# A change to a kernel

A Trainium2 kernel in raw Bass. Each change is traced through the code before it is run; then its result is given, and at the end why.

## The inputs

The reference program's inputs, by name, type and shape:

~~~text
L0_attn_x: float32 [8, 512, 128]
L0_attn_Wq: float32 [128, 128]
L0_attn_bq: float32 [128]
L0_attn_Wk: float32 [128, 128]
L0_attn_bk: float32 [128]
L0_attn_Wv: float32 [128, 128]
L0_attn_bv: float32 [128]
L0_attn_Wo: float32 [128, 128]
L0_attn_bo: float32 [128]
L0_attn_Wq_lsr: float32 [16, 8, 32]
L0_attn_Wk_lsr: float32 [16, 8, 32]
L0_ffn_ln_w: float32 [128]
L0_ffn_ln_b: float32 [128]
L0_ffn_router_w: float32 [128, 8]
L0_ffn_gate_w: float32 [8, 128, 256]
L0_ffn_up_w: float32 [8, 128, 256]
L0_ffn_down_w: float32 [8, 256, 128]
L0_ffn_sh_gate: float32 [128, 256]
L0_ffn_sh_up: float32 [128, 256]
L0_ffn_sh_down: float32 [256, 128]
L0_c: float32 [8, 128]
L0_wmod: float32 [128, 768]
L1_attn_Wk: float32 [128, 128]
L1_attn_Wv: float32 [128, 128]
L1_attn_Wr: float32 [128, 128]
L1_attn_Wo: float32 [128, 128]
L1_attn_time_decay: float32 [128]
L1_attn_time_first: float32 [128]
L1_attn_time_mix_key: float32 [128]
L1_attn_time_mix_value: float32 [128]
L1_attn_time_mix_receptance: float32 [128]
L1_ffn_Win: float32 [128, 64]
L1_ffn_bin_: float32 [64]
L1_ffn_W1: float32 [64, 16]
L1_ffn_b1: float32 [64, 16]
L1_ffn_W2: float32 [64, 16]
L1_ffn_b2: float32 [64]
L1_ffn_Wout: float32 [64, 128]
L1_ffn_bout: float32 [128]
L1_c: float32 [8, 128]
L1_wmod: float32 [128, 768]
~~~

## The kernel

This version passes the check below. Parts that the changes do not touch are left out, as marked.

~~~python
from contextlib import ExitStack
import concourse.bass as bass
from concourse import mybir
F32 = mybir.dt.float32
BF16 = mybir.dt.bfloat16
ALU = mybir.AluOpType
ACT = mybir.ActivationFunctionType
AX_X = mybir.AxisListType.X
P = 128
D = 128
B, T = 8, 512
NB = T // P
H, DH, RANK = 16, 8, 32
HG = 4
NG = H // HG
# ... lines 16 to 18 left out
E, HID = 8, 256
HC = HID // P
M, INNER = 64, 16
HP = INNER // 2
EPS = 1e-5
NEG = -1.0e30
# ... lines 25 to 30 stand in the diff
        eng.wait_ge(sem, value)
def wait_apart(eng, sem, value, passed):
    if isinstance(value, int):
        wait(eng, sem, value)
    else:
        eng.wait_ge(sem, value)
        eng.sem_inc(passed, 1)
# ... lines 38 to 40 left out
def build(nc, ctx, a, out):
    def sb(name, shape, dt=F32, c=ctx):
        return c.enter_context(nc.sbuf_tensor(name, shape, dt))
    def sem(name):
        return ctx.enter_context(nc.semaphore(name))
    ps = ctx.enter_context(nc.psum_tensor("ps", [P, 8, 512], F32))
    xT = sb("xT", [D, B, T])
    ident = sb("ident", [P, P])
    identb = sb("identb", [P, P], BF16)
    neghalf = sb("neghalf", [P, NB])
    one_col = sb("one_col", [P, 1])
    mod = [sb(f"mod{l}", [D, 6, B]) for l in range(2)]
# ... lines 53 to 55 left out
    def col(name):
        i = NAMES.index(name)
        return vec[:, i:i + 1]
# ... lines 59 to 63 left out
    gu_w = sb("gu_w", [D, E, 2 * HID])
    down_w = sb("down_w", [P, E, HC, D])
    shg_w = sb("shg_w", [D, HID])
    shu_w = sb("shu_w", [D, HID])
    shd_w = sb("shd_w", [P, HC, D])
    router_w = sb("router_w", [D, E])
    Wmix = sb("Wmix", [D, 6, D])
    WoR = sb("WoR", [D, D])
    Win2 = sb("Win2", [D, 2, M])
    Wc = sb("Wc", [P, HP, D])
    w1p = sb("w1p", [P, HP])
    b1p = sb("b1p", [P, HP])
    setup(nc, a, sb, sem, ps, xT, ident, identb, neghalf, one_col, mod, col, WqP, WkP, WvT, WoT, gab,
          gu_w, down_w, shg_w, shu_w, shd_w, router_w, Wmix, WoR, Win2, Wc, w1p, b1p)
# ... lines 78 to 89 stand in the diff
        def sb(name, shape, dt=F32):
            return sb0(name, shape, dt, c)
        raw = sb("raw", [P, 4, D])
# ... lines 93 to 110 left out
        consts_ready, turned, folded, copied = sem("consts_ready"), sem("turned"), sem("folded"), sem("copied")
# ... lines 112 to 123 left out
        for q in range(2):
            half = slice(M * q, M * (q + 1))
# ... lines 126 to 213 left out
                dve.tensor_tensor(col("cst"), col("bout"), ps[:, 0, 302:303], ALU.add)
# ... lines 215 to 225 left out
                dve.tensor_scalar(col("ntd"), col("ntd"), -1.0, None, ALU.mult)
# ... lines 227 to 267 left out
def attention(nc, a, sb, sem, ps, xT, ident, identb, neghalf, mod, col, WqP, WkP, WvT, WoT, gab):
    x_in = [sb(f"x_in{p}", [P, NB, D]) for p in range(2)]
    xn = sb("xn", [P, NB, D])
    hT = sb("hT", [D, T])
    mv = sb("mv_a", [P, NB, 2])
    stats = sb("stats_a", [P, NB, 6])
    rstd = sb("rstd_a", [P, NB])
# ... lines 275 to 279 left out
    V = [sb(f"V{p}", [P, NB, D]) for p in range(2)]
# ... lines 281 to 290 left out
    PR = sb("PR", [P, HG, 1280])
# ... lines 292 to 295 left out
    SEG = {0: (0, 512), 1: (512, 384), 3: (896, 128), 2: (1024, 256)}
# ... lines 297 to 300 left out
    init_done, mask_done = sem("init_done"), sem("mask_done")
    stats_chain, pool_chain, xn_ready = sem("stats_chain"), sem("pool_chain"), sem("xn_ready")
# ... lines 303 to 309 left out
    ynt_filled, ynt_ready, o_filled, x_done = sem("ynt_filled"), sem("ynt_ready"), sem("o_filled"), sem("x_done")
    INIT = 10
    RING = 2
    passed = sem("a_passed")
# ... lines 314 to 322 left out
    N1, N2 = len(UNITS1), len(UNITS2)
# ... lines 324 to 328 left out
    with nc.Block() as block:
# ... lines 330 to 380 left out
            def rstd_of(b):
                wait_apart(pool, stats_chain, 2 * NB * (b + 1), passed)
                pool.tensor_scalar(rstd[:], mv[:, :, 1], EPS, None, ALU.add).then_inc(pool_chain, 1)
                pool.wait_ge(pool_chain, 2 * b + 1)
                pool.tensor_tensor(rstd[:], rstd[:], neghalf[:], ALU.pow).then_inc(pool_chain, 1)
# ... lines 386 to 540 left out
            def one(b):
                return slice(b, b + 1) if isinstance(b, int) else bass.ds(b, 1)
# ... lines 543 to 607 left out
        def _(dve):
# ... lines 609 to 620 left out
            def norm_stats(b, par):
                dve.wait_ge(x_loaded, 16 * (b + 1))
                for n in range(NB):
                    dve.bn_stats(stats[:, n, :], x_in[par][:, n, :]).then_inc(stats_chain, 1)
                dve.wait_ge(stats_chain, 2 * NB * b + NB)
                wait(dve, pool_chain, 2 * b)
                wait_apart(dve, xn_ready, b, passed)
                for n in range(NB):
                    dve.bn_aggr(mv[:, n, :], stats[:, n, :]).then_inc(stats_chain, 1)
            def normalize(b, par):
                dve.wait_ge(pool_chain, 2 * b + 2)
                dve.wait_ge(stats_chain, 2 * NB * (b + 1))
                wait(dve, ht_filled, b)
                for n in range(NB):
                    last = dve.tensor_scalar(xn[:, n, :], x_in[par][:, n, :], mv[:, n, 0:1], rstd[:, n:n + 1],
                                             ALU.subtract, ALU.mult)
                last.then_inc(xn_ready, 1)
# ... lines 638 to 673 left out
            def divide(b):
                dve.wait_ge(yt_filled, b + 1)
                turned = ps[:, 0:NG, :].rearrange("p g (n h r) -> p g n h r", n=NB, h=HG)
# ... lines 677 to 681 left out
                for n in range(NB):
                    dve.tensor_tensor(yn[:, n, :, :].rearrange("p (g h) d -> p g h d", g=NG), turned[:, :, n, :, 0:DH],
                                      rec[:, :, n, :].unsqueeze(3).to_broadcast([P, NG, HG, DH]),
                                      ALU.mult).then_inc(yn_ready, 1)
            def add_output(b):
                dve.wait_ge(o_filled, b + 1)
                one = slice(b, b + 1) if isinstance(b, int) else bass.ds(b, 1)
                dve.scalar_tensor_tensor(xT[:, b, :], Y, mod[:, GATE, one], xT[:, b, :],
                                         ALU.mult, ALU.add).then_inc(x_done, 1)
# ... lines 691 to 696 left out
            def sequence(b, par, nxt, nxt2):
# ... lines 698 to 703 left out
                if nxt2:
                    normalize(b + 2, par)
                add_output(b)
                if nxt2:
                    split(b + 2, par)
            with dve.Fori(0, B // 2 - 1) as i:
                for par in range(2):
# ... lines 711 to 725 stand in the diff
    xn = [sb(f"xnm{k}", [P, NB, D]) for k in range(2)]
# ... lines 727 to 733 stand in the diff
    count_i = sb("count_i", [P, BLOCKS, E], mybir.dt.int32)
    prio = sb("prio", [P, BLOCKS, E])
    steps_P = sb("steps_P", [P, E, BLOCKS])
    tile_no = sb("tile_no", [P, TILES, E - 1])
    before = sb("before", [P, P])
    ones = sb("ones_m", [P, P])
    top, topkey, th_top = sb("top", [P, BLOCKS]), sb("topkey", [P, BLOCKS]), sb("th_top", [P, BLOCKS])
# ... lines 741 to 743 left out
    none = sb("none_m", [P, E * BLOCKS])
    sums = sb("sums", [P, E * BLOCKS + 1])
    count = sb("count", [P, E])
    over = sb("over", [P, E, BLOCKS])
    etiles = sb("etiles", [P, E])
    first = sb("first", [P, E + 1])
# ... lines 750 to 756 stand in the diff
    th = [sb(f"thm{c}", [P, T]) for c in range(HC)]
    sil = [sb(f"sil{c}", [P, T]) for c in range(HC)]
    hid = [sb(f"hid{p}", [P, HC, T]) for p in range(2)]
    tin = [sb(f"tin{k}", [P, ROW]) for k in range(GROUP)]
    tn = [sb(f"tn{p}", [D, P]) for p in range(2)]
    tth = [sb(f"tth{p}", [P, HID]) for p in range(2)]
    tsil = [sb(f"tsil{p}", [P, HID]) for p in range(2)]
# ... lines 764 to 771 stand in the diff
    G, U, OUT = [ps[:, 0, :], ps[:, 1, :]], [ps[:, 2, :], ps[:, 3, :]], ps[:, 7, :]
    TIN, TGU = [ps[:, 5, 0:P], ps[:, 6, 0:P]], [ps[:, 0, :], ps[:, 1, :]]
    THT, TY = [ps[:, 2, 0:HID], ps[:, 3, 0:HID]], [ps[:, 4, 0:D], ps[:, 7, 0:D]]
    consts, zero_ready, zeroed = sem("m_consts"), sem("m_zero_ready"), sem("m_zeroed")
    init_dve = sem("m_init_dve")
    xc_ready, h_ready, h_kept, n_ready = sem("m_xc_ready"), sem("m_h_ready"), sem("m_h_kept"), sem("m_n_ready")
    n_kept, rows_kept, logits_filled = sem("m_n_kept"), sem("m_rows_kept"), sem("m_logits")
    tokens_filled = [sem(f"m_tokens{k}") for k in range(2)]
    turned = [sem(f"m_turned{k}") for k in range(2)]
    stats_chain = [sem(f"m_stats{k}") for k in range(2)]
    rstd_chain = [sem(f"m_rstd{k}") for k in range(2)]
    xn_ready = [sem(f"m_xn{k}") for k in range(2)]
    route, th_ready, counted, scattered = sem("m_route"), sem("m_th_top"), sem("m_counted"), sem("m_scattered")
    gu_filled, tanh_ready, silu_ready, hid_ready = sem("m_gu"), sem("m_tanh"), sem("m_silu"), sem("m_hid")
    down_done, shared_added = sem("m_down"), sem("m_shared_added")
    t_loaded = [sem(f"m_t_loaded{k}") for k in range(GROUP)]
# ... lines 788 to 795 stand in the diff
    def one(b):
        return slice(b, b + 1) if isinstance(b, int) else bass.ds(b, 1)
    def blocks(b):
        return slice(NB * b, NB * (b + 1)) if isinstance(b, int) else bass.ds(NB * b, NB)
    def late(b, n):
        return not isinstance(b, int) or b >= n
# ... lines 802 to 825 left out
    with nc.Block() as block:
        @block.sync
        def _(sp):
# ... lines 829 to 832 left out
            def store(t, k):
                half = (k // 2) % 2
                wait_apart(sp, t_out, t + 2, passed)
                if isinstance(t, int):
                    dst = sorted_out[t * P:(t + 2) * P, :]
                else:
                    dst = sorted_out[bass.ds(t * P, 2 * P), :]
                sp.dma_start(dst.rearrange("(n p) f -> p n f", p=P), tout[half][:]).then_inc(t_stored[half], 16)
            def step(t, k):
                if late(t, GROUP):
                    wait_apart(sp, t_hid, t - GROUP + 1, passed)
                src = sorted_in[t * P:(t + 1) * P, :] if isinstance(t, int) else sorted_in[bass.ds(t * P, P), :]
                sp.dma_start(tin[k][:], src).then_inc(t_loaded[k], 16)
                if k % 2 and late(t, GROUP + 1):
                    store(t - GROUP - 1, k - 1)
# ... lines 848 to 858 left out
        def _(pool):
# ... lines 860 to 867 left out
            def rstd_of(k, b):
                pool.wait_ge(stats_chain[k], 2 * NB * (b + 1))
                if late(b, 1):
                    wait_apart(pool, xn_ready[k], b, passed)
                pool.tensor_scalar(rstd[k][:], mv[k][:, :, 1], EPS, None, ALU.add).then_inc(rstd_chain[k], 1)
                pool.wait_ge(rstd_chain[k], 2 * b + 1)
                pool.tensor_tensor(rstd[k][:], rstd[k][:], neghalf[:], ALU.pow).then_inc(rstd_chain[k], 1)
            def step(s, par, do_first, do_second):
                if do_first:
                    rstd_of(0, s + 1)
                if do_second:
                    rstd_of(1, s)
                    wait_apart(pool, xn_ready[1], s + 1, passed)
                    pool.tensor_copy(rows[:, blocks(s), 0:D], xn[1][:]).then_inc(rows_kept, 1)
                    wait_apart(pool, n_ready, s + 1, passed)
                    pool.tensor_copy(nall[:, s, :], nT[par][:]).then_inc(n_kept, 1)
# ... lines 884 to 892 left out
            pool.iota(count_t, pattern=[[1, TILES], [0, E - 1]], base=0, channel_multiplier=0).then_inc(consts, 1)
# ... lines 894 to 896 left out
            norm_steps(pool, lambda s, par, f, g: step(s, par, f, g) if not (isinstance(s, int) and s < 0) else None)
            pool.wait_ge(zeroed, 16 * (TILES // ZT))
            pool.wait_ge(route, ROWS_READY)
# ... lines 900 to 914 stand in the diff
            def turn(bank, src, signal):
                for n in range(NB):
                    last = pe.transpose(bank[:, cols(n)], src(n), ident[:])
                last.then_inc(signal, 1)
            def step(s, par, do_first, do_second):
                new = 1 - par
                if do_first:
                    pe.wait_ge(xc_ready, s + 2)
                    wait(pe, xn_ready[0], s + 1)
                    turn(PA, lambda n: xc[new][:, cols(n)], tokens_filled[0])
                if do_second:
                    pe.wait_ge(h_ready, s + 1)
                    wait(pe, xn_ready[1], s)
                    turn(PC, lambda n: hT[par][:, cols(n)], tokens_filled[1])
                if do_first:
                    pe.wait_ge(xn_ready[0], s + 2)
                    wait(pe, h_ready, s + 1)
                    turn(PB, lambda n: xn[0][:, n, :], turned[0])
                if do_second:
                    pe.wait_ge(xn_ready[1], s + 1)
                    wait(pe, n_ready, s)
# ... lines 936 to 1005 left out
            def group(i, first_group, last_group):
# ... lines 1007 to 1009 left out
                for k in range(GROUP):
                    if not (last_group and k >= GROUP - 2):
                        n = (k + 2) % GROUP
                        if not isinstance(t, int):
                            pe.wait_ge(t_loaded[n], 16 * (i + 1 + (k + 2) // GROUP))
# ... lines 1015 to 1018 left out
                    if not (first_group and k == 0):
                        down(t + k - 1, (k - 1) % GROUP, experts[k - 1 - lo])
                if last_group:
                    down(t + GROUP - 1, GROUP - 1, experts[GROUP - 1 - lo])
            group(0, True, False)
# ... lines 1024 to 1039 stand in the diff
                if late(b, 2):
                    act.wait_ge(tokens_filled[0], b - 1)
                act.activation(xc[par][:], xT[:, b, :], ACT.Copy).then_inc(xc_ready, 1)
            def step(s, par, do_first, do_second):
                new = 1 - par
                if do_first:
                    if late(s, 1):
                        act.wait_ge(tokens_filled[1], s)
                    act.wait_ge(turned[0], s + 2)
                    if late(s, 1):
                        act.wait_ge(h_kept, s)
                    act.activation(hT[new][:], PB, ACT.Identity, bias=mod[:, FIRST + SHIFT, one(s + 1)],
                                   scale=mod[:, FIRST + SCALE1, one(s + 1)]).then_inc(h_ready, 1)
                if do_second:
# ... lines 1054 to 1056 left out
                    act.wait_ge(turned[1], s + 1)
                    act.activation(nT[par][:], PD, ACT.Identity, bias=col("ln_b"), scale=col("ln_w")).then_inc(n_ready, 1)
                if do_first:
                    act.wait_ge(h_ready, s + 2)
                    act.activation(hall[:, s + 1, :], hT[new][:], ACT.Copy).then_inc(h_kept, 1)
# ... lines 1062 to 1104 left out
        def _(dve):
            done = [0]
            def link(ins):
                ins.then_inc(route, 1)
                done[0] += 1
                dve.wait_ge(route, done[0])
            def norm_stats(k, b):
                dve.wait_ge(tokens_filled[k], b + 1)
                bank = (PA, PC)[k]
                for m in range(NB):
                    dve.bn_stats(stats[k][:, m, :], bank[:, m * P:(m + 1) * P]).then_inc(stats_chain[k], 1)
                dve.wait_ge(stats_chain[k], 2 * NB * b + NB)
                wait(dve, rstd_chain[k], 2 * b)
                wait_apart(dve, xn_ready[k], b, passed)
                for m in range(NB):
                    dve.bn_aggr(mv[k][:, m, :], stats[k][:, m, :]).then_inc(stats_chain[k], 1)
            def normalize(k, b):
                bank = (PA, PC)[k]
                dve.wait_ge(rstd_chain[k], 2 * b + 2)
                dve.wait_ge(stats_chain[k], 2 * NB * (b + 1))
                wait(dve, turned[k], b)
                if k == 1:
                    wait(dve, rows_kept, b)
                for m in range(NB):
                    last = dve.tensor_scalar(xn[k][:, m, :], bank[:, m * P:(m + 1) * P], mv[k][:, m, 0:1],
                                             rstd[k][:, m:m + 1], ALU.subtract, ALU.mult)
                last.then_inc(xn_ready[k], 1)
            def step(s, par, do_first, do_second):
                if do_first:
                    norm_stats(0, s + 1)
                if do_second:
                    norm_stats(1, s)
                if do_first:
                    normalize(0, s + 1)
                if do_second:
                    normalize(1, s)
# ... lines 1141 to 1178 left out
            def shared(b, par, do_up, do_down):
# ... lines 1180 to 1187 left out
                if do_down:
                    dve.wait_ge(down_done, b)
                    dve.tensor_tensor(hall[:, b - 1, :], hall[:, b - 1, :], OUT, ALU.add).then_inc(shared_added, 1)
            dve.wait_ge(h_kept, B)
            shared_steps(dve, shared)
            def hidden(t, k):
                two = k % 2
                dve.wait_ge(t_th, t + 1)
                dve.scalar_tensor_tensor(tsil[two][:], tth[two][:], 1.0, TGU[two][:, 0:HID], ALU.add,
                                         ALU.mult).then_inc(t_sil, 1)
# ... lines 1198 to 1200 left out
                dve.scalar_tensor_tensor(thid[two][:], tsil[two][:], tin[k][:, D + 1:D + 2], TGU[two][:, HID:],
                                         ALU.mult, ALU.mult).then_inc(t_hid, 1)
            def output(t, k, i):
                half, two = (k // 2) % 2, k % 2
                dve.wait_ge(t_down, t + 1)
                if two == 0 and late(t, 4):
                    dve.wait_ge(t_stored[half], 16 * (GROUP // 4 * i + k // 4))
                dve.tensor_copy(tout[half][:, two, :], TY[two]).then_inc(t_out, 1)
            def tile(t, k, i):
                if not (isinstance(t, int) and t + 1 >= TILES):
                    hidden(t + 1, (k + 1) % GROUP)
                if late(t, 1):
                    output(t - 1, (k - 1) % GROUP, i)
# ... lines 1214 to 1239 stand in the diff
    den = sb("den", [D, T + 1])
    arg = sb("arg", [D, 4, T])
    ex = sb("ex", [D, 4, T])
    mo = sb("mo", [D, T])
    e2v = sb("e2v", [D, T])
    n1, n2 = sb("n1", [D, T]), sb("n2", [D, T])
    d1 = sb("d1", [D, T])
    numer, denom, recd = sb("numer", [D, T]), sb("denom", [D, T]), sb("recd", [D, T])
# ... lines 1248 to 1261 stand in the diff
    xn_ready = [sem(f"t_xn{k}") for k in range(2)]
    h_ready = [sem(f"t_h{k}") for k in range(2)]
    kvr_filled, th_ready, scan_chain, ex_ready = sem("t_kvr"), sem("t_thr"), sem("t_chain"), sem("t_ex")
    pool_done, y_ready, o_filled, xm_ready = sem("t_pool"), sem("t_y"), sem("t_o"), sem("t_xm")
# ... lines 1266 to 1488 stand in the diff
        "L0_attn_Wo", "L0_attn_bo", "L0_attn_Wq_lsr", "L0_attn_Wk_lsr", "L0_ffn_ln_w", "L0_ffn_ln_b",
        "L0_ffn_router_w", "L0_ffn_gate_w", "L0_ffn_up_w", "L0_ffn_down_w", "L0_ffn_sh_gate",
        "L0_ffn_sh_up", "L0_ffn_sh_down", "L0_c", "L0_wmod", "L1_attn_Wk", "L1_attn_Wv", "L1_attn_Wr",
# ... lines 1492 to 1509 left out
~~~

## The check

Each version is built for the chip and then run in the instruction-level simulator with its race detector on. The run must end, and the outputs must be finite and agree with the reference within bounds. A version can fail by a data race, a semaphore race, a deadlock, NaN or inf, wrong values, a read of memory that it has not written, or a refusal by the build. The simulator fills memory that was never written with NaN and refuses most reads of bytes that still belong to an earlier tile. The race detector takes semaphore waits and drains, with what follows from them, as order. Queue order serves between TensorE's matmuls and transposes, except in the row-tile case below; on another engine it does not order a compute instruction's write after an earlier compute instruction's read, whatever the distance. It also counts as data races, when nothing orders them, two engines on one PSUM bank and 32-partition quadrant, reads included; two matmuls from different row tiles of one tiling mode into one bank and quadrant; and two Pool instructions in which different Q7 cores both read or both write the same 16 partitions, the cores being counted from each operand's start partition. A wait on an engine's compute instruction covers its earlier compute instructions. Most reads of SBUF or PSUM bytes last written under another tensor's name are refused, padding included.

## Change 1, to the kernel above

~~~diff
--- before.py
+++ after.py
@@ -25,6 +25,9 @@
 SCALE = 1.0 / RANK ** 0.5
 TINY_MX = -1.0e38
 GATE_MIN = 0.25
+BLOCKS = B * NB
+GROUP = 8
+TILES = GROUP * (-(-(BLOCKS + E - 1) // GROUP))
 SHIFT, SCALE1, GATE = 0, 1, 2
 def wait(eng, sem, value):
     if not (isinstance(value, int) and value <= 0):
@@ -78,12 +81,15 @@
     with ExitStack() as c:
         attention(nc, a, lambda n, s, dt=F32: sb(n, s, dt, c), sem, ps, xT, ident, identb, neghalf,
                   mod[0], col, WqP, WkP, WvT, WoT, gab)
+    hall = sb("hall", [D, B, T])
+    pos_i = sb("pos_i", [P, BLOCKS], mybir.dt.int32)
+    sorted_out = nc.dram_tensor("sorted_out", (TILES * P, D), F32, kind="Internal").ap()
     with ExitStack() as c:
         moe(nc, lambda n, s, dt=F32: sb(n, s, dt, c), sem, ps, xT, ident, neghalf, mod[0], col,
-            gu_w, down_w, shg_w, shu_w, shd_w, router_w)
+            gu_w, down_w, shg_w, shu_w, shd_w, router_w, hall, pos_i, sorted_out)
     with ExitStack() as c:
-        mixing(nc, out, lambda n, s, dt=F32: sb(n, s, dt, c), sem, ps, xT, ident, neghalf, mod[1],
-               col, Wmix, WoR, Win2, Wc, w1p, b1p)
+        mixing(nc, out, lambda n, s, dt=F32: sb(n, s, dt, c), sem, ps, xT, ident, neghalf, mod[0],
+               mod[1], col, Wmix, WoR, Win2, Wc, w1p, b1p, hall, pos_i, sorted_out)
 def setup(nc, a, sb0, sem, ps, xT, ident, identb, neghalf, one_col, mod, col, WqP, WkP, WvT, WoT, gab,
           gu_w, down_w, shg_w, shu_w, shd_w, router_w, Wmix, WoR, Win2, Wc, w1p, b1p):
     with ExitStack() as c:
@@ -711,15 +717,12 @@
                     sequence(2 * i + par, par, True, True)
             sequence(B - 2, 0, True, False)
             sequence(B - 1, 1, False, False)
-def moe(nc, sb, sem, ps, xT, ident, neghalf, mod, col, gu_w, down_w, shg_w, shu_w, shd_w, router_w):
+def moe(nc, sb, sem, ps, xT, ident, neghalf, mod, col, gu_w, down_w, shg_w, shu_w, shd_w, router_w,
+        hall, pos_i, sorted_out):
     FIRST = 3
-    BLOCKS = B * NB
-    GROUP = 8
-    TILES = GROUP * (-(-(BLOCKS + E - 1) // GROUP))
     ROW = D + 4
     ZT = 10
     sorted_in = nc.dram_tensor("sorted_in", (TILES * P, ROW), F32, kind="Internal").ap()
-    sorted_out = nc.dram_tensor("sorted_out", (TILES * P, D), F32, kind="Internal").ap()
     xc = [sb(f"xc{p}", [D, T]) for p in range(2)]
     hT = [sb(f"hTm{p}", [D, T]) for p in range(2)]
     nT = [sb(f"nTm{p}", [D, T]) for p in range(2)]
@@ -727,7 +730,6 @@
     stats = [sb(f"stats_m{k}", [P, NB, 6]) for k in range(2)]
     mv = [sb(f"mv_m{k}", [P, NB, 2]) for k in range(2)]
     rstd = [sb(f"rstd_m{k}", [P, NB]) for k in range(2)]
-    hall = sb("hall", [D, B, T])
     nall = sb("nall", [D, B, T])
     rows = sb("rows", [P, BLOCKS, ROW])
     zeros = sb("zeros_m", [P, ZT, ROW])
@@ -750,7 +752,6 @@
     shift = sb("shift", [P, E])
     place = sb("place", [P, BLOCKS, E])
     pos = sb("pos", [P, BLOCKS])
-    pos_i = sb("pos_i", [P, BLOCKS], mybir.dt.int32)
     later = sb("later", [P, TILES, E - 1])
     expert = sb("expert", [P, TILES])
     expert_i = sb("expert_i", [P, TILES], mybir.dt.int32)
@@ -764,8 +765,6 @@
     thid = [sb(f"thid{p}", [P, HID]) for p in range(2)]
     thT = [sb(f"thT{p}", [P, HC, P]) for p in range(2)]
     tout = [sb(f"tout{p}", [P, 2, D]) for p in range(2)]
-    back = [sb(f"back{p}", [P, NB, D]) for p in range(2)]
-    total = sb("total", [D, T])
     PA, PB, PC, PD = (ps[:, k, :] for k in range(4))
     LOG = ps[:, 4, 0:BLOCKS * E].rearrange("p (n e) -> p n e", e=E)
     RANKS, TOTALS = ps[:, 5, 0:BLOCKS * E], ps[:, 6, 0:BLOCKS * E]
@@ -788,8 +787,6 @@
     t_stored = [sem(f"m_t_stored{p}") for p in range(2)]
     t_in, t_n, t_gu, t_th, t_sil, t_hid = (sem(f"m_t_{k}") for k in ("in", "n", "gu", "th", "sil", "hid"))
     t_turned, t_hT, t_down, t_out = (sem(f"m_t_{k}") for k in ("turned", "hT", "down", "out"))
-    fetched = [sem(f"m_fetched{p}") for p in range(2)]
-    back_turned, total_ready, x_done = sem("m_back_turned"), sem("m_total"), sem("m_x_done")
     passed = sem("m_passed")
     CONSTS = 11
     TOP_READY, HERE_READY, ROWS_READY, EXPERTS_READY = 1, 5, 19, 22
@@ -900,15 +897,6 @@
             for n in range(BLOCKS):
                 pool.indirect_dma_start(sorted_in, bass.IndirectOffsetOnAxis(pos_i[:, n:n + 1], 0),
                                         rows[:, n, :], None).then_inc(scattered, 16)
-            for half in range(2):
-                pool.wait_ge(t_stored[half], 16 * (TILES // 4))
-            for b in range(B):
-                if b >= 2:
-                    pool.wait_ge(back_turned, b - 1)
-                for n in range(NB):
-                    pool.indirect_dma_start(back[b % 2][:, n, :], None, sorted_out,
-                                            bass.IndirectOffsetOnAxis(pos_i[:, NB * b + n:NB * b + n + 1], 0)
-                                            ).then_inc(fetched[b % 2], 16)
         @block.tensor
         def _(pe):
             cols = lambda n: slice(n * P, (n + 1) * P)
@@ -1024,16 +1012,6 @@
             with pe.Fori(1, TILES // GROUP - 1) as i:
                 group(i, False, False)
             group(TILES // GROUP - 1, False, True)
-            def join(b, par, i):
-                pe.wait_ge(fetched[par], 16 * NB * (i + 1))
-                if late(b, 1):
-                    pe.wait_ge(total_ready, b)
-                turn(PA, lambda n: back[par][:, n, :], back_turned)
-            join(0, 0, 0)
-            join(1, 1, 0)
-            with pe.Fori(1, B // 2) as i:
-                for q in range(2):
-                    join(2 * i + q, q, i)
         @block.scalar
         def _(act):
             def copy_x(b, par):
@@ -1214,26 +1192,19 @@
             hidden(0, 0)
             tile_steps(dve, tile)
             output(TILES - 1, GROUP - 1, TILES // GROUP - 1)
-            def join(b):
-                dve.wait_ge(back_turned, b + 1)
-                if late(b, 1):
-                    dve.wait_ge(x_done, b)
-                dve.tensor_tensor(total[:], hall[:, b, :], PA, ALU.add).then_inc(total_ready, 1)
-                dve.wait_ge(total_ready, b + 1)
-                dve.scalar_tensor_tensor(xT[:, b, :], total[:], mod[:, FIRST + GATE, one(b)], xT[:, b, :],
-                                         ALU.mult, ALU.add).then_inc(x_done, 1)
-            join(0)
-            with dve.Fori(1, B) as b:
-                join(b)
-def mixing(nc, out, sb, sem, ps, xT, ident, neghalf, mod, col, Wmix, WoR, Win2, Wc, w1p, b1p):
-    xc = sb("xc_t", [D, T])
+def mixing(nc, out, sb, sem, ps, xT, ident, neghalf, mod0, mod, col, Wmix, WoR, Win2, Wc, w1p, b1p, hall, pos_i,
+           sorted_out):
+    GATE0 = 3 + GATE
+    back = [sb(f"back{p}", [P, NB, D]) for p in range(2)]
+    total = sb("total", [D, T])
+    xc = [sb(f"xc_t{p}", [D, T]) for p in range(2)]
     hp = sb("hp", [D, T + 1])
     xm = [sb(f"xm{p}", [D, T]) for p in range(2)]
     xn = [sb(f"xnt{k}", [P, NB, D]) for k in range(2)]
     stats = [sb(f"stats_t{k}", [P, NB, 6]) for k in range(2)]
     mv = [sb(f"mv_t{k}", [P, NB, 2]) for k in range(2)]
     rstd = [sb(f"rstd_t{k}", [P, NB]) for k in range(2)]
-    ones = sb("ones_t", [D, T])
+    nmean = [sb(f"nmean_t{k}", [P, NB]) for k in range(2)]
     tdB = sb("tdB", [D, T])
     mx = sb("mx", [D, T + 1])
     num = sb("num", [D, T + 1])
@@ -1248,14 +1219,18 @@
     thr = sb("thr", [D, T])
     ry, y = sb("ry", [D, T]), sb("y_t", [D, T])
     h2 = sb("h2", [D, T])
-    s = sb("s_mlp", [P, T])
+    units = sb("s_mlp", [P, T])
     RR = 4
     r = [sb(f"relu{k}", [P, T]) for k in range(RR)]
     mlp = sb("mlp", [D, T])
     xo = sb("xo", [D, T])
     y_out = [sb(f"y_out{p}", [P, NB, D]) for p in range(2)]
     PA, PB, K, V, R, S, O, O2 = (ps[:, k, :] for k in range(8))
-    init_done, xc_ready = sem("t_init"), sem("t_xc")
+    NORM_IN, NORM_OUT = (PA, S), (PB, O2)
+    init_done, init_dve = sem("t_init"), sem("t_init_dve")
+    fetched = [sem(f"t_fetched{p}") for p in range(2)]
+    back_turned, total_ready, xc_ready = sem("t_back_turned"), sem("t_total"), sem("t_xc")
+    tokens_filled = [sem(f"t_tokens{k}") for k in range(2)]
     turned = [sem(f"t_turned{k}") for k in range(2)]
     stats_chain = [sem(f"t_stats{k}") for k in range(2)]
     rstd_chain = [sem(f"t_rstd{k}") for k in range(2)]
@@ -1266,223 +1241,263 @@
     s_filled, s_ready, relu_ready, relu_used = sem("t_s_filled"), sem("t_s"), sem("t_relu"), sem("t_relu_used")
     mlp_chain, xo_turned, yo_ready, stored = sem("t_mlp"), sem("t_xo_turned"), sem("t_yo"), sem("t_stored")
     passed = sem("t_passed")
-    CH = 13
+    MX, ARG1, MO, ARG3, E2V, NUM, DEN, N2, REC, RY = range(1, 11)
+    CH = RY
+    ARG0, ARG2, N1, D1, NUMER, DENOM = range(1, 7)
+    PCH = DENOM
+    RSTEPS = 4
+    EXPS = 3
+    before, now = slice(0, T), slice(1, T + 1)
     def one(b):
         return slice(b, b + 1) if isinstance(b, int) else bass.ds(b, 1)
+    def late(b, n):
+        return not isinstance(b, int) or b >= n
     def steps(eng, step):
-        step(0, 0, True, False)
-        step(1, 1, True, True)
-        with eng.Fori(0, B // 2 - 1) as i:
+        step(-1, 1, True, False, False)
+        step(0, 0, True, True, False)
+        step(1, 1, True, True, True)
+        with eng.Fori(1, B // 2 - 1) as i:
             for q in range(2):
-                step(2 * i + 2 + q, q, True, True)
-        step(B, 0, False, True)
+                step(2 * i + q, q, True, True, True)
+        step(B - 2, 0, True, True, True)
+        step(B - 1, 1, False, True, True)
+        step(B, 0, False, False, True)
     with nc.Block() as block:
         @block.sync
         def _(sp):
             def store(b, par):
-                wait(sp, stored, 16 * b) if isinstance(b, int) else wait_apart(sp, stored, 16 * b, passed)
+                wait_apart(sp, stored, 16 * b, passed)
                 sp.wait_ge(yo_ready, b + 1)
                 sp.dma_start(out[b].rearrange("(n p) f -> p n f", p=P), y_out[par][:]).then_inc(stored, 16)
-            steps(sp, lambda b, par, mix, mlp: store(b - 1, 1 - par) if mlp else None)
+            steps(sp, lambda s, par, front, mix, with_mlp: store(s - 1, 1 - par) if with_mlp else None)
             sp.wait_ge(stored, 16 * B)
         @block.gpsimd
         def _(pool):
+            def fetch(b):
+                if b >= 2:
+                    pool.wait_ge(back_turned, b - 1)
+                for n in range(NB):
+                    pool.indirect_dma_start(back[b % 2][:, n, :], None, sorted_out,
+                                            bass.IndirectOffsetOnAxis(pos_i[:, NB * b + n:NB * b + n + 1], 0)
+                                            ).then_inc(fetched[b % 2], 16)
+            fetch(0)
             pool.memset(hp[:, 0:1], 0.0).then_inc(init_done, 1)
             pool.memset(mx[:, 0:1], TINY_MX).then_inc(init_done, 1)
             pool.memset(num[:, 0:1], 0.0).then_inc(init_done, 1)
             pool.memset(den[:, 0:1], 0.0).then_inc(init_done, 1)
             def rstd_of(k, b):
                 pool.wait_ge(stats_chain[k], 2 * NB * (b + 1))
-                wait_apart(pool, xn_ready[k], b, passed)
+                wait(pool, xn_ready[k], b)
                 pool.tensor_scalar(rstd[k][:], mv[k][:, :, 1], EPS, None, ALU.add).then_inc(rstd_chain[k], 1)
-                pool.wait_ge(rstd_chain[k], 2 * b + 1)
+                pool.tensor_scalar(nmean[k][:], mv[k][:, :, 0], -1.0, None, ALU.mult).then_inc(rstd_chain[k], 1)
+                pool.wait_ge(rstd_chain[k], RSTEPS * b + 1)
                 pool.tensor_tensor(rstd[k][:], rstd[k][:], neghalf[:], ALU.pow).then_inc(rstd_chain[k], 1)
-            def step(b, par, mix, mlp):
+                pool.wait_ge(rstd_chain[k], RSTEPS * b + 3)
+                pool.tensor_tensor(nmean[k][:], nmean[k][:], rstd[k][:], ALU.mult).then_inc(rstd_chain[k], 1)
+            for s in range(-1, B + 1):
+                front, mix, with_mlp = s + 1 < B, 0 <= s < B, s >= 1
                 if mix:
-                    rstd_of(0, b)
-                if mlp:
-                    rstd_of(1, b - 1)
+                    pool.wait_ge(scan_chain, CH * s + MX)
+                    pool.tensor_tensor(arg[:, 0, :], mx[:, before], mx[:, now], ALU.subtract).then_inc(pool_done, 1)
+                    pool.wait_ge(scan_chain, CH * s + MO)
+                    pool.tensor_tensor(arg[:, 2, :], mx[:, before], mo[:], ALU.subtract).then_inc(pool_done, 1)
+                if with_mlp:
+                    rstd_of(1, s - 1)
                 if mix:
-                    pool.wait_ge(scan_chain, CH * b + 4)
-                    pool.tensor_tensor(arg[:, 2, :], mx[:, 0:T], mo[:], ALU.subtract).then_inc(pool_done, 1)
-                    pool.wait_ge(ex_ready, 2 * b + 2)
-                    pool.wait_ge(scan_chain, CH * b + 7)
-                    pool.tensor_tensor(n1[:], ex[:, 2, :], num[:, 0:T], ALU.mult).then_inc(pool_done, 1)
-                    pool.wait_ge(scan_chain, CH * b + 8)
-                    pool.tensor_tensor(d1[:], ex[:, 2, :], den[:, 0:T], ALU.mult).then_inc(pool_done, 1)
-            steps(pool, step)
+                    pool.wait_ge(ex_ready, EXPS * s + 3)
+                    pool.wait_ge(scan_chain, CH * s + NUM)
+                    pool.tensor_tensor(n1[:], ex[:, 2, :], num[:, before], ALU.mult).then_inc(pool_done, 1)
+                    pool.wait_ge(scan_chain, CH * s + DEN)
+                    pool.tensor_tensor(d1[:], ex[:, 2, :], den[:, before], ALU.mult).then_inc(pool_done, 1)
+                    pool.wait_ge(pool_done, PCH * s + D1)
+                    pool.tensor_tensor(denom[:], d1[:], ex[:, 3, :], ALU.add).then_inc(pool_done, 1)
+                if front:
+                    rstd_of(0, s + 1)
+                if mix:
+                    pool.wait_ge(scan_chain, CH * s + N2)
+                    pool.tensor_tensor(numer[:], n1[:], n2[:], ALU.add).then_inc(pool_done, 1)
+                if s + 2 < B:
+                    fetch(s + 2)
         @block.tensor
         def _(pe):
+            def cols(n):
+                return slice(n * P, (n + 1) * P)
             def turn(bank, src, signal):
                 for n in range(NB):
-                    last = pe.transpose(bank[:, n * P:(n + 1) * P], src(n), ident[:])
+                    last = pe.transpose(bank[:, cols(n)], src(n), ident[:])
                 last.then_inc(signal, 1)
-            def cols(n):
-                return slice(n * P, (n + 1) * P)
-            def step(b, par, mix, mlp):
+            def step(s, par, front, mix, with_mlp, i=None):
                 old = 1 - par
-                if mix:
-                    pe.wait_ge(xc_ready, b + 1)
-                    wait(pe, h_ready[1], b - 1)
-                    turn(PA, lambda n: xc[:, cols(n)], turned[0])
-                    pe.wait_ge(xn_ready[0], b + 1)
+                if front:
+                    pe.wait_ge(fetched[old], 8 * NB * (s + 1 + (2 - old)))
+                    wait(pe, xn_ready[0], s + 1)
+                    turn(PA, lambda n: back[old][:, n, :], back_turned)
+                if with_mlp:
+                    pe.wait_ge(xm_ready, s)
+                    wait(pe, yo_ready, s - 1)
+                    turn(S, lambda n: xm[old][:, cols(n)], tokens_filled[1])
+                if front:
+                    pe.wait_ge(xc_ready, s + 2)
+                    turn(PA, lambda n: xc[old][:, cols(n)], tokens_filled[0])
+                if with_mlp:
+                    pe.wait_ge(xn_ready[1], s)
+                    wait(pe, mlp_chain, 2 * (s - 1))
+                    turn(O2, lambda n: xn[1][:, n, :], turned[1])
+                if front:
+                    pe.wait_ge(xn_ready[0], s + 2)
+                    wait(pe, h_ready[0], s + 1)
                     turn(PB, lambda n: xn[0][:, n, :], turned[0])
-                if mlp:
-                    pe.wait_ge(xm_ready, b)
+                if with_mlp:
+                    pe.wait_ge(h_ready[1], s)
+                    pe.matmul(S, Win2[:].rearrange("p q m -> p (q m)"), h2[:], start=True, stop=True).then_inc(s_filled, 1)
+                    for p in range(HP):
+                        pe.wait_ge(relu_ready, HP * (s - 1) + p + 1)
+                        pe.matmul(O2, Wc[:, p, :], r[p % RR][:], start=(p == 0), stop=(p == HP - 1)).then_inc(relu_used, 1)
+                if front:
+                    pe.wait_ge(h_ready[0], s + 2)
                     if mix:
-                        pe.wait_ge(xn_ready[0], b + 1)
-                    turn(PA, lambda n: xm[old][:, cols(n)], turned[1])
-                if mix:
-                    pe.wait_ge(h_ready[0], b + 1)
-                    wait(pe, y_ready, b)
+                        pe.wait_ge(scan_chain, CH * s + N2)
+                        pe.wait_ge(th_ready, s + 1)
                     for k, bank in enumerate((K, V, R)):
                         pe.matmul(bank, Wmix[:, 2 * k, :], hp[:, 1:T + 1], start=True, stop=False)
                         pe.matmul(bank, Wmix[:, 2 * k + 1, :], hp[:, 0:T], start=False, stop=True).then_inc(kvr_filled, 1)
-                if mlp:
-                    pe.wait_ge(xn_ready[1], b)
-                    turn(PB, lambda n: xn[1][:, n, :], turned[1])
-                    pe.wait_ge(h_ready[1], b)
-                    wait(pe, yo_ready, b - 1)
-                    pe.matmul(S, Win2[:].rearrange("p q m -> p (q m)"), h2[:], start=True, stop=True).then_inc(s_filled, 1)
-                    wait(pe, mlp_chain, 2 * (b - 1))
-                    for p in range(HP):
-                        pe.wait_ge(relu_ready, HP * (b - 1) + p + 1)
-                        pe.matmul(O2, Wc[:, p, :], r[p % RR][:], start=(p == 0), stop=(p == HP - 1)).then_inc(relu_used, 1)
                 if mix:
-                    pe.wait_ge(y_ready, b + 1)
-                    wait(pe, xm_ready, b)
+                    pe.wait_ge(y_ready, s + 1)
+                    wait(pe, xm_ready, s)
                     pe.matmul(O, WoR[:], y[:], start=True, stop=True).then_inc(o_filled, 1)
-                if mlp:
-                    pe.wait_ge(mlp_chain, 2 * b)
-                    pe.wait_ge(s_ready, b)
+                if with_mlp:
+                    pe.wait_ge(mlp_chain, 2 * s)
+                    pe.wait_ge(s_ready, s)
                     turn(S, lambda n: xo[:, cols(n)], xo_turned)
-            pe.wait_ge(init_done, 6)
+            pe.wait_ge(init_done, 4)
             steps(pe, step)
         @block.scalar
         def _(act):
-            act.wait_ge(init_done, 6)
-            def step(b, par, mix, mlp):
+            def normalize(k, b):
+                act.wait_ge(rstd_chain[k], RSTEPS * (b + 1))
+                wait(act, turned[k], b)
+                for n in range(NB):
+                    last = act.activation(xn[k][:, n, :], NORM_IN[k][:, n * P:(n + 1) * P], ACT.Identity,
+                                          bias=nmean[k][:, n:n + 1], scale=rstd[k][:, n:n + 1])
+                last.then_inc(xn_ready[k], 1)
+            def step(s, par, front, mix, with_mlp):
+                def relu(p):
+                    n = HP * (s - 1) + p
+                    if late(s, 2) or p >= RR:
+                        act.wait_ge(relu_used, n - RR + 1)
+                    act.activation(r[p % RR][:], units[:], ACT.Relu, bias=b1p[:, p:p + 1],
+                                   scale=w1p[:, p:p + 1]).then_inc(relu_ready, 1)
                 if mix:
-                    wait(act, xm_ready, b)
-                    act.activation(xc[:], xT[:, b, :], ACT.Copy).then_inc(xc_ready, 1)
-                    act.wait_ge(turned[0], 2 * b + 2)
-                    wait(act, kvr_filled, 3 * b)
-                    act.activation(hp[:, 1:T + 1], PB, ACT.Identity, bias=mod[:, SHIFT, one(b)],
-                                   scale=mod[:, SCALE1, one(b)]).then_inc(h_ready[0], 1)
-                if mix:
-                    act.wait_ge(kvr_filled, 3 * b + 3)
-                    wait(act, scan_chain, CH * b)
-                    act.activation(thr[:], R, ACT.Tanh, scale=0.5).then_inc(th_ready, 1)
-                if mlp:
-                    act.wait_ge(turned[1], 2 * b)
-                    wait(act, s_filled, b - 1)
-                    act.activation(h2[:], PB, ACT.Identity, bias=mod[:, 3 + SHIFT, one(b - 1)],
-                                   scale=mod[:, 3 + SCALE1, one(b - 1)]).then_inc(h_ready[1], 1)
-                    act.wait_ge(s_filled, b)
-                    act.activation(s[:], S, ACT.Identity, bias=col("bin")).then_inc(s_ready, 1)
-                    act.wait_ge(s_ready, b)
-                def relu(p):
-                    n = HP * (b - 1) + p
-                    if p < RR:
-                        wait(act, relu_used, HP * (b - 1) - RR + p + 1)
-                    else:
-                        act.wait_ge(relu_used, HP * (b - 1) + (p - RR + 1))
-                    act.activation(r[p % RR][:], s[:], ACT.Relu, bias=b1p[:, p:p + 1],
-                                   scale=w1p[:, p:p + 1]).then_inc(relu_ready, 1)
-                if mlp:
+                    act.wait_ge(scan_chain, CH * s + ARG1)
+                    act.activation(ex[:, 1, :], arg[:, 1, :], ACT.Exp).then_inc(ex_ready, 1)
+                    act.wait_ge(pool_done, PCH * s + ARG0)
+                    act.activation(ex[:, 0, :], arg[:, 0, :], ACT.Exp, bias=col("ntd")).then_inc(ex_ready, 1)
+                    act.wait_ge(pool_done, PCH * s + ARG2)
+                    act.wait_ge(scan_chain, CH * s + ARG3)
+                    act.activation(ex[:, 2:4, :], arg[:, 2:4, :], ACT.Exp).then_inc(ex_ready, 1)
+                if with_mlp:
+                    normalize(1, s - 1)
+                    act.wait_ge(turned[1], s)
+                    wait(act, s_filled, s - 1)
+                    act.activation(h2[:], O2, ACT.Identity, bias=mod[:, 3 + SHIFT, one(s - 1)],
+                                   scale=mod[:, 3 + SCALE1, one(s - 1)]).then_inc(h_ready[1], 1)
+                    act.wait_ge(s_filled, s)
+                    if late(s, 2):
+                        act.wait_ge(relu_ready, HP * (s - 1))
+                    act.activation(units[:], S, ACT.Identity, bias=col("bin")).then_inc(s_ready, 1)
+                    act.wait_ge(s_ready, s)
                     for p in range(RR):
                         relu(p)
-                if mix:
-                    act.wait_ge(scan_chain, CH * b + 3)
-                    wait(act, scan_chain, CH * b)
-                    act.activation(ex[:, 0:2, :], arg[:, 0:2, :], ACT.Exp).then_inc(ex_ready, 1)
-                    act.wait_ge(pool_done, 3 * b + 1)
-                    act.wait_ge(scan_chain, CH * b + 5)
-                    act.activation(ex[:, 2:4, :], arg[:, 2:4, :], ACT.Exp).then_inc(ex_ready, 1)
-                if mlp:
+                if front:
+                    normalize(0, s + 1)
+                    act.wait_ge(turned[0], s + 2)
+                    wait(act, kvr_filled, 3 * (s + 1))
+                    act.activation(hp[:, 1:T + 1], PB, ACT.Identity, bias=mod[:, SHIFT, one(s + 1)],
+                                   scale=mod[:, SCALE1, one(s + 1)]).then_inc(h_ready[0], 1)
+                if with_mlp:
                     for p in range(RR, HP):
                         relu(p)
-                    act.wait_ge(xo_turned, b)
-                    if not isinstance(b, int) or b >= 3:
-                        act.wait_ge(stored, 16 * (b - 2))
+                if mix:
+                    act.wait_ge(kvr_filled, 3 * s + 3)
+                    wait(act, scan_chain, CH * s)
+                    act.activation(thr[:], R, ACT.Tanh, scale=0.5).then_inc(th_ready, 1)
+                if with_mlp:
+                    act.wait_ge(xo_turned, s)
+                    if late(s, 3):
+                        act.wait_ge(stored, 16 * (s - 2))
                     act.activation(y_out[1 - par][:].rearrange("p n f -> p (n f)"), S, ACT.Copy).then_inc(yo_ready, 1)
             steps(act, step)
         @block.vector
         def _(dve):
-            dve.memset(ones[:], 1.0).then_inc(init_done, 1)
-            dve.wait_ge(init_done, 5)
-            dve.tensor_scalar(tdB[:], ones[:], col("ntd"), None, ALU.mult).then_inc(init_done, 1)
-            dve.wait_ge(init_done, 6)
+            dve.memset(mo[:], 1.0).then_inc(init_dve, 1)
+            dve.wait_ge(init_dve, 1)
+            dve.tensor_scalar(tdB[:], mo[:], col("ntd"), None, ALU.mult).then_inc(init_dve, 1)
+            dve.wait_ge(init_dve, 2)
+            dve.wait_ge(init_done, 4)
             def norm_stats(k, b):
-                dve.wait_ge(turned[k], 2 * b + 1)
+                dve.wait_ge(tokens_filled[k], b + 1)
                 for n in range(NB):
-                    dve.bn_stats(stats[k][:, n, :], PA[:, n * P:(n + 1) * P]).then_inc(stats_chain[k], 1)
+                    dve.bn_stats(stats[k][:, n, :], NORM_IN[k][:, n * P:(n + 1) * P]).then_inc(stats_chain[k], 1)
                 dve.wait_ge(stats_chain[k], 2 * NB * b + NB)
-                wait(dve, rstd_chain[k], 2 * b)
-                wait_apart(dve, xn_ready[k], b, passed)
+                wait_apart(dve, rstd_chain[k], RSTEPS * b, passed)
                 for n in range(NB):
                     dve.bn_aggr(mv[k][:, n, :], stats[k][:, n, :]).then_inc(stats_chain[k], 1)
-            def normalize(k, b):
-                dve.wait_ge(rstd_chain[k], 2 * b + 2)
-                dve.wait_ge(stats_chain[k], 2 * NB * (b + 1))
-                wait(dve, turned[k], 2 * b)
-                for n in range(NB):
-                    last = dve.tensor_scalar(xn[k][:, n, :], PA[:, n * P:(n + 1) * P], mv[k][:, n, 0:1],
-                                             rstd[k][:, n:n + 1], ALU.subtract, ALU.mult)
-                last.then_inc(xn_ready[k], 1)
-            def step(b, par, mix, mlp_too):
-                def link(ins, n):
+            def step(s, par, front, mix, with_mlp):
+                def link(ins):
                     ins.then_inc(scan_chain, 1)
                 def after(n):
-                    dve.wait_ge(scan_chain, CH * b + n)
+                    dve.wait_ge(scan_chain, CH * s + n)
                 if mix:
-                    norm_stats(0, b)
-                    normalize(0, b)
-                if mlp_too:
-                    norm_stats(1, b - 1)
-                    normalize(1, b - 1)
+                    dve.wait_ge(kvr_filled, 3 * s + 3)
+                    wait(dve, pool_done, PCH * s)
+                    link(dve.tensor_tensor_scan(mx[:, now], tdB[:], K, TINY_MX, ALU.add, ALU.max))
+                    after(MX)
+                    wait(dve, ex_ready, EXPS * s)
+                    link(dve.tensor_tensor(arg[:, 1, :], K, mx[:, now], ALU.subtract))
+                    link(dve.scalar_tensor_tensor(mo[:], K, col("tf"), mx[:, before], ALU.add, ALU.max))
+                    after(MO)
+                    link(dve.scalar_tensor_tensor(arg[:, 3, :], K, col("tf"), mo[:], ALU.add, ALU.subtract))
+                if with_mlp:
+                    norm_stats(1, s - 1)
+                if front:
+                    dve.wait_ge(back_turned, s + 2)
+                    if late(s, 1):
+                        dve.wait_ge(tokens_filled[0], s)
+                    dve.tensor_tensor(total[:], hall[:, s + 1, :], PA, ALU.add).then_inc(total_ready, 1)
+                    dve.wait_ge(total_ready, s + 2)
+                    dve.scalar_tensor_tensor(xc[1 - par][:], total[:], mod0[:, GATE0, one(s + 1)], xT[:, s + 1, :],
+                                             ALU.mult, ALU.add).then_inc(xc_ready, 1)
                 if mix:
-                    before, now = slice(0, T), slice(1, T + 1)
-                    dve.wait_ge(kvr_filled, 3 * b + 3)
-                    wait(dve, pool_done, 3 * b)
-                    wait(dve, ex_ready, 2 * b)
-                    link(dve.tensor_tensor_scan(mx[:, now], tdB[:], K, TINY_MX, ALU.add, ALU.max), 1)
-                    after(1)
-                    link(dve.scalar_tensor_tensor(arg[:, 0, :], mx[:, before], col("ntd"), mx[:, now],
-                                                  ALU.add, ALU.subtract), 2)
-                    link(dve.tensor_tensor(arg[:, 1, :], K, mx[:, now], ALU.subtract), 3)
-                    link(dve.scalar_tensor_tensor(mo[:], K, col("tf"), mx[:, before], ALU.add, ALU.max), 4)
-                    after(4)
-                    link(dve.scalar_tensor_tensor(arg[:, 3, :], K, col("tf"), mo[:], ALU.add, ALU.subtract), 5)
-                    dve.wait_ge(ex_ready, 2 * b + 1)
-                    link(dve.tensor_tensor(e2v[:], ex[:, 1, :], V, ALU.mult), 6)
-                    after(6)
-                    link(dve.tensor_tensor_scan(num[:, now], ex[:, 0, :], e2v[:], 0.0, ALU.mult, ALU.add), 7)
-                    link(dve.tensor_tensor_scan(den[:, now], ex[:, 0, :], ex[:, 1, :], 0.0, ALU.mult, ALU.add), 8)
-                    dve.wait_ge(ex_ready, 2 * b + 2)
-                    link(dve.tensor_tensor(n2[:], ex[:, 3, :], V, ALU.mult), 9)
-                if mlp_too:
-                    dve.wait_ge(relu_used, HP * b)
-                    dve.tensor_scalar(mlp[:], O2, col("cst"), mod[:, 3 + GATE, one(b - 1)], ALU.add,
+                    dve.wait_ge(ex_ready, EXPS * s + 1)
+                    link(dve.tensor_tensor(e2v[:], ex[:, 1, :], V, ALU.mult))
+                    after(E2V)
+                    dve.wait_ge(ex_ready, EXPS * s + 2)
+                    link(dve.tensor_tensor_scan(num[:, now], ex[:, 0, :], e2v[:], 0.0, ALU.mult, ALU.add))
+                    link(dve.tensor_tensor_scan(den[:, now], ex[:, 0, :], ex[:, 1, :], 0.0, ALU.mult, ALU.add))
+                    dve.wait_ge(ex_ready, EXPS * s + 3)
+                    link(dve.tensor_tensor(n2[:], ex[:, 3, :], V, ALU.mult))
+                if front:
+                    norm_stats(0, s + 1)
+                if mix:
+                    dve.wait_ge(pool_done, PCH * s + DENOM)
+                    link(dve.reciprocal(recd[:], denom[:]))
+                    after(REC)
+                    dve.wait_ge(pool_done, PCH * s + NUMER)
+                    dve.wait_ge(th_ready, s + 1)
+                    link(dve.scalar_tensor_tensor(ry[:], thr[:], 1.0, numer[:], ALU.add, ALU.mult))
+                    after(RY)
+                    wait(dve, o_filled, s)
+                    dve.scalar_tensor_tensor(y[:], ry[:], 0.5, recd[:], ALU.mult, ALU.mult).then_inc(y_ready, 1)
+                if with_mlp:
+                    dve.wait_ge(relu_used, HP * s)
+                    dve.tensor_scalar(mlp[:], O2, col("cst"), mod[:, 3 + GATE, one(s - 1)], ALU.add,
                                       ALU.mult).then_inc(mlp_chain, 1)
-                    dve.wait_ge(mlp_chain, 2 * (b - 1) + 1)
-                    wait(dve, xo_turned, b - 1)
+                    dve.wait_ge(mlp_chain, 2 * (s - 1) + 1)
+                    wait(dve, xo_turned, s - 1)
                     dve.tensor_tensor(xo[:], mlp[:], xm[1 - par][:], ALU.add).then_inc(mlp_chain, 1)
                 if mix:
-                    dve.wait_ge(pool_done, 3 * b + 3)
-                    after(9)
-                    link(dve.tensor_tensor(denom[:], d1[:], ex[:, 3, :], ALU.add), 10)
-                    link(dve.tensor_tensor(numer[:], n1[:], n2[:], ALU.add), 11)
-                    after(10)
-                    link(dve.reciprocal(recd[:], denom[:]), 12)
-                    after(11)
-                    dve.wait_ge(th_ready, b + 1)
-                    link(dve.scalar_tensor_tensor(ry[:], thr[:], 1.0, numer[:], ALU.add, ALU.mult), 13)
-                    after(13)
-                    wait(dve, o_filled, b)
-                    dve.scalar_tensor_tensor(y[:], ry[:], 0.5, recd[:], ALU.mult, ALU.mult).then_inc(y_ready, 1)
-                    dve.wait_ge(o_filled, b + 1)
-                    dve.scalar_tensor_tensor(xm[par][:], O, mod[:, GATE, one(b)], xc[:], ALU.mult,
+                    dve.wait_ge(o_filled, s + 1)
+                    dve.scalar_tensor_tensor(xm[par][:], O, mod[:, GATE, one(s)], xc[par][:], ALU.mult,
                                              ALU.add).then_inc(xm_ready, 1)
             steps(dve, step)
 _INS = ["L0_attn_x", "L0_attn_Wq", "L0_attn_bq", "L0_attn_Wk", "L0_attn_bk", "L0_attn_Wv", "L0_attn_bv",
~~~

### Trace

1. Hunks in order.
   - Module constants: BLOCKS = 32, GROUP = 8, TILES = 8·ceil(39/8) = 40.
   - `build`: `hall`, `pos_i`, `sorted_out` move out of `moe`'s stack. `mixing` gains mod[0] and these three.
   - `moe`: loses `back`, `total`, `fetched`, `back_turned`, `total_ready`, `x_done`, the Pool gather, and both `join` loops.
   - `mixing` buffers: `back`, `total`, two `xc`, `nmean`. Banks: NORM_IN = (PA, S) are banks 0 and 5, NORM_OUT = (PB, O2) are banks 1 and 7.
   - `mixing` streams: all five rewritten, with three-stage steps from s = -1 to B. Pool is fully unrolled; ACT normalizes; init splits into `init_done` and `init_dve`.

2. Do the removed gather waits leave a hole at the end of `moe`? The removed lines waited `t_stored[half]` for 16·10. The gather in `mixing`, `fetch(0)`, has no such wait. What remains is the end of `moe`'s `nc.Block()` and SP's lines 848 to 858, left out. The last printed store in `step` covers only tiles t - 9 and t - 8; later stores and any final wait on `t_stored` are in the unseen lines. `sp.wait_ge(stored, 16 * B)` in `mixing` shows that style at an end. DVE's printed waits on `t_stored` reach only 16·(…): output(39) has two = 1 and so has no wait on it. This stays open on unseen lines and is not decided by guessing.

3. Space. `hall` is 16 KiB per partition and `pos_i` 128 bytes; both were inside `moe` and now outlive it. In `mixing` the growth is hall 16 KiB, back 4 KiB, total 2 KiB, one xc 2 KiB, less `ones` 2 KiB: about 22 KiB. `mixing` holds roughly forty 2 KiB buffers, near 90 KiB, plus xT 16 KiB and permanent weights (gu_w 16 KiB, down_w 8 KiB, others about 12 KiB). That is below 208 KiB with room. `moe` shrinks by 6 KiB.

4. Step schedule. par: s = -1 gives 1, s = 0 gives 0, s = 1 gives 1; Fori i = 1, 2 gives s = 2 to 5; then 6, 7, 8. Every s from -1 to 8 appears once. Token block s+1 has parity 1 - par = old. `back[old]` matches b % 2, and xc[old] holds block s+1, later read as xc[par] in its mix step.

5. PE fetched count: `8 * NB * (s + 1 + (2 - old))`. At s = -1, old = 0: 32·2 = 64 = 16·4·1. At s = 0, old = 1: 32·2 = 64. At s = 1, old = 0: 32·4 = 128, the second on parity 0. At s = 2, old = 1: 128. At s = 6, block 7: 32·8 = 256, the fourth. These are right. Two batches on one semaphore: fetch(2) waits back_turned 1, which follows PE's wait on 64, so no increments overlap a wait. The register form is linear in s.

6. Bank PA, first trips. PE turns back into PA after xn_ready[0] ≥ s+1 (ACT's previous normalize). DVE reads PA for `total` after back_turned s+2; `back_turned` for block b is b+1, and s+1+1 agrees. Next, PE waits xc_ready s+2, which follows total on DVE, then overwrites PA. DVE's bn_stats waits tokens_filled[0] s+2. ACT normalize waits RSTEPS·(b+1) on rstd_chain, downstream of both bn_aggr and bn_stats. No two engines meet in PA. DVE's reads of PA in block s+1's stats precede ACT's reads by stats_chain → Pool → rstd_chain.

7. `total` rewriting: write at s after previous scalar_tensor_tensor read it. `late(s, 1): wait tokens_filled[0], s`. At s = 1 this is ≥ 1, block 0 only, while block 1's use at s = 0 posts tokens_filled 2. Is the previous read ordered? At s = 0 total reads for block 1 finish with xc_ready 2; PE waits xc_ready 2 before tokens_filled 2. The write at s = 1 is of block 2, wait value 1. But DVE waited back_turned s+2 = 3, which PE posts in step 1 after its step-0 wait on xc_ready 2, in program order. So the read is covered. At s = 0: back_turned 2 is after PE's xc_ready 1. Closed. xc[old] rewriting: at s = 1 it is xc[0], read by PE for tokens 1 (wait closes it) and by DVE's xm at s = 0; that xm posts xm_ready 1. Is it awaited before? PE step 1 has with_mlp: but back_turned 3 comes first, ahead of xm_ready. DVE's own norm_stats(1, 0) precedes the front part: it waits tokens_filled[1] 1, and PE turns S after xm_ready 1. So it is ordered.

8. S and O2. PE turn(S) waits yo_ready s-1, the ACT read of S for the earlier block. DVE stats then ACT normalize(1) read S. Then `pe.matmul(S…)` waits h_ready[1] s, after normalize. ACT reads S after s_filled. `turn(S, xo)` waits s_ready and mlp_chain 2s. O2: turn waits mlp_chain 2(s-1); ACT h2 reads; matmul on O2 follows relu_ready, after h_ready; DVE waits relu_used HP·s. Closed.

9. K, V, R. PE overwrites after N2 and th_ready s+1; K readers on DVE precede N2 and V is read by N2. N2 for s = CH·s + 8. The order on PE: front kvr for s+1 waits th_ready s+1; ACT posts thr after kvr_filled 3s+3, and after normalize(0, s+1) and hp. hp writes wait kvr_filled 3(s+1), fine. At s = 0: kvr_filled 3 came in step -1.

10. Deadlock pass, step 1. DVE: mx, arg1, mo, arg3, norm_stats(1, 0) (PE turn S needs xm 1, done), total needs back_turned 3, before it on PE. Pool: arg0, arg2, rstd_of(1, 0), n1 needs ex 3 and NUM. ACT: ex1, ex0, ex2:4, then normalize(1). ex1 needs only ARG1. DVE e2v after. PE: xc tokens 3 needs DVE front, before e2v. PE then waits xn_ready[1], from ACT after rstd_of(1). Pool: denom, rstd_of(0, 2), needs norm_stats(0) after N2. numer after that. DVE recd waits DENOM = 6?

11. The indices: `ARG0, ARG2, N1, D1, NUMER, DENOM = range(1, 7)`, so NUMER = 5, DENOM = 6. Pool issue order: arg0 (1), arg2 (2), n1 (3), d1 (4), denom (5), rstd_of, numer (6). `recd` waits 6, hence after numer; `ry` waits 5, already met. Is that a cycle? numer comes after rstd_of(0, s+1), which needs norm_stats(0), issued on DVE before recd, and N2, also before it. So recd merely waits longer. Correct, since 6 covers both; Pool's semaphore reaches 6 only after all six.

12. Can waits meet on swapped increments? pool_done comes from Pool alone. The Trainium skill says the cores of consecutive Pool instructions are not synchronised, but completion of an instruction needs all cores. denom reads d1 after wait D1 = 4. numer reads n1, covered by that same wait, and n2 by N2. Rewriting: denom at s+1 waits D1 of s+1, whose DEN is after `y` work? DVE recd (scan_chain REC) precedes DEN of s+1 in count, so its read is covered. numer's read by ry is covered by N2 of s+1. arg0 at s+1 against ACT's read: waits MX of s+1 on scan_chain; DVE waits ex_ready 3s only after MX. Yet DVE's n2 waited EXPS·s+3 earlier and mx for s+1 follows. Closed. n1 rewriting: read by numer on Pool itself; ordered by scan_chain from DVE, which awaited 6.

13. Pool rstd_of: nmean written, waits 4b+1 then rstd pow, waits 4b+3, multiply reads nmean and rstd. rstd_chain 4b+3 means the first three completed. WAR: rstd and nmean rewrite after xn_ready[k] b. That wait is `wait` where `wait_apart` stood; Pool is unrolled so b is an int. DVE's mv rewrite waits rstd_chain 4b via wait_apart; stats reread by bn_aggr is covered. DVE's stats rewrite after earlier bn_aggr: for k = 0 at s, tokens_filled[0] s+2 is downstream of xn_ready[0] s+1 and so of bn_aggr. For k = 1, tokens_filled[1] follows yo_ready only at s-1, itself after xn. Closed.

14. Carry columns: `mx[:, 0:1]` is constant per block; `mx` rewriting at s+1 waits pool_done 6(s+1), and DVE's own reads (arg1, mo) finished earlier by scan_chain: MO through after(MO), arg1 before it. num rewriting: n1 reads covered. `ex` rewriting: ex1 at s+1 waits ARG1; den's and e2v's reads precede in scan_chain; n1, denom reads by Pool precede via DVE's waits. `ex[:,0]` likewise. `arg1` write waits ex_ready 3s. `arg3` against ACT's third Exp: same. mo: Pool's arg2 read covered by pool_done. First mo against tdB's read of mo: init_dve 2. e2v: NUM read it, covered by ry's earlier waits.

15. ACT: `units` rewriting waits relu_ready HP(s-1); relu p ≥ 4 at s = 1, n = 4: relu_used ≥ 1. r slot reuse for s ≥ 2, p = 0: n = 8, wait 5, right. h2 rewriting waits s_filled. xn[k] rewriting waits turned[k] b. thr rewriting waits scan_chain 10s, RY included. ACT's first write to hp[:,1:] against Pool's memset are distinct columns; PE waits init_done 4. y_out: stored 16(s-2) before slot reuse. At s = 3, block 2 reuses slot 0: stored ≥ 16. Stores serialise through wait_apart, so no mixed increments.

16. PE deadlock tail, step s: PE waits relu_ready 8 of block s-1 before kvr for s+1; ACT relu 4..7 come after normalize(0, s+1) and hp. normalize(0) needs rstd_of(0), after Pool's denom and DVE's norm_stats(0), which waits tokens_filled[0], early on PE. hp needs turned[0] s+2, before the relu matmuls on PE. relu p = 4 waits relu_used, whose matmuls follow on PE. No cycle. Then thr waits kvr 3s+3, from the step before. DVE ry needs thr; y; mlp needs relu_used; xm needs o_filled, and PE reaches O after kvr, which waits N2 and th. Then xo turn. ACT yo waits xo_turned. SP waits yo. Pool fetch(s+2) waits back_turned s+1, from step s-1. Closed.

17. Legality. ACT Identity with pointer bias and scale, PSUM input, fp32: allowed. ACT `ex[:,0]` Exp with bias `col("ntd")`: replaces the removed add. The `mx` scan reads K in PSUM and tdB in SBUF, one PSUM input. `hall` reads PA once. Pool never names PSUM. Values: bias -mean·rstd gives (x - mean)·rstd. arg0 = old - new + ntd, as before. Residual: xc = xT + gate·total; hall includes the shared output through shared_added, and blocks separate `moe`. xo uses xm[1-par], block s-1.

18. Weighing: every printed hazard closes. The riskiest new access is Pool's `fetch(0)` on `sorted_out`, no longer behind printed `t_stored` waits; its ordering rests on left-out SP lines and the Block end. Among printed lines the riskiest is DVE's rewrite of `xc`, closed by `dve.wait_ge(tokens_filled[k], b + 1)` in norm_stats(1). Forecast: passing is the likelier result, with a race on `sorted_out` the main alternative.

Verdict before the run: it passes the check (chance of passing: 73 in 100).

### Result

The version deadlocked.

~~~text
DeadlockException: Deadlock detected!
simulate(): machine quiescent with 13 timeline(s) still parked — deadlock:
  Core 0: ACT waits for PE, PE waits for ACT.
  The program has branches, so an instruction said to be still to come may never run.
  Core 0: ACT is stuck at I-6782 (Activation, kernel.py:1407): t_s_filled (Sem225) is 0 and must be >= 1. PE I-6362 (Matmult, kernel.py:1352) would add 1, but comes 5 instructions after I-6356, where PE is stuck; 5 more instructions would add to it.
  Core 0: PE is stuck at I-6356 (EventSemaphore, just before kernel.py:1327): t_xn0 (Sem213) is 2 and must be >= 3. ACT I-6793 (Activation, kernel.py:1380) would add 1, but comes 9 instructions after I-6782, where ACT 
~~~

## Trying a fix

The two waits face each other at s = 1. ACT is stuck at `act.wait_ge(s_filled, s)`: t_s_filled is 0 and must be 1. PE is stuck at `pe.wait_ge(xn_ready[0], s + 2)`: t_xn0 is 2 and must be 3. That third increment ends `normalize(0, s + 1)`, which ACT issues after its `s_filled` wait; the message is cut inside this part. The increment of `s_filled` is PE's matmul into S, which the change placed after the PB turn. A repair has to put that matmul before PE's wait on `xn_ready[0]`. The relu matmuls must stay behind the PB turn, since ACT's second four relus follow `hp`, which waits for `turned[0]`. Moving only the wait and matmul on PE keeps ACT's order.

~~~diff
--- before.py
+++ after.py
@@ -1344,4 +1344,6 @@
                     wait(pe, mlp_chain, 2 * (s - 1))
                     turn(O2, lambda n: xn[1][:, n, :], turned[1])
+                    pe.wait_ge(h_ready[1], s)
+                    pe.matmul(S, Win2[:].rearrange("p q m -> p (q m)"), h2[:], start=True, stop=True).then_inc(s_filled, 1)
                 if front:
                     pe.wait_ge(xn_ready[0], s + 2)
@@ -1349,6 +1351,4 @@
                     turn(PB, lambda n: xn[0][:, n, :], turned[0])
                 if with_mlp:
-                    pe.wait_ge(h_ready[1], s)
-                    pe.matmul(S, Win2[:].rearrange("p q m -> p (q m)"), h2[:], start=True, stop=True).then_inc(s_filled, 1)
                     for p in range(HP):
                         pe.wait_ge(relu_ready, HP * (s - 1) + p + 1)
~~~

ACT's `h2` needs only `turned[1]` and the earlier `s_filled`, so PE reaches the S matmul; ACT then runs four relus and `normalize(0, s + 1)`, which frees the PB turn. The later relus find their matmuls next on PE. S is still overwritten only after ACT's `h_ready[1]`, and no count or space total changes. The remaining risk is a second fault in later steps, or final values, that the early deadlock hid; the recounted chains show none. Chance of passing: 87 in 100.

The patched version passed the check.

The run confirms that having the S matmul ahead of the wait for `xn_ready[0]` removes the cycle; the patched version was not run on a chip. It cures the fault and keeps the change; on PE, only the matmul into S and its wait moved, to before the PB turn. "The relu matmuls must stay behind the PB turn" is true only for p from RR up. "A repair has to put that matmul before PE's wait on `xn_ready[0]`" is too strict: by the printed waits, `normalize(0, s + 1)` just before ACT's `s_filled` wait would do too (untested).

## Why change 1 failed

What decides is the order of waits on each queue, as the code gives it. The Trainium skill (TensorE page) says that matmuls start and complete in program order, only LDWEIGHTS being pulled ahead, and that ScalarE is strict FIFO. Before the change `normalize` ran on DVE, whose queue holds no wait on `s_filled`. A chip would hang too (not run).

The trace in hindsight. Step 16 went wrong. It wrote "hp needs turned[0] s+2, before the relu matmuls on PE", which is true, and then concluded "No cycle.", which is false. It listed what `normalize(0)` needs from Pool and DVE, but not what stands before it on ACT's own queue: `act.wait_ge(s_filled, s)`. Nor did it place `pe.matmul(S, ...)` against `pe.wait_ge(xn_ready[0], s + 2)`.

Step 10 began the s = 1 walk but followed PE only as far as its wait for `xn_ready[1]`, one wait short of the cycle. Step 8 closed S with "ACT reads S after s_filled", which settles data order but not progress.

Step 18's "every printed hazard closes" took over step 16's false conclusion. Its alternative, a race on `sorted_out`, is not in the message, and the patched version passed with those lines untouched.

To carry over. When a pipeline stage moves to another engine, write both engines' queues for the first step where all stages run, and for each wait check that its increment does not sit, directly or through other engines, behind a wait on something later in the first queue.
